# A change to a kernel

A Trainium2 kernel in Tile for eight cores. Each change is traced through the code before it is run; then its result is given, and at the end why.

## The inputs

From the reference program:

~~~python
kernel_name = 'mk_sandwich_d1_jaxref_r8_552990'
~~~

The reference program's inputs, by name, type and shape, before any split over the cores:

~~~text
L0_attn_values: bfloat16 [8, 256, 128]
L0_attn_input_weights: bfloat16 [128, 128]
L0_attn_output_weight: bfloat16 [128, 128]
L0_ffn_centroids: bfloat16 [8, 128]
L0_ffn_ln_g: bfloat16 [8, 128]
L0_ffn_ln_b: bfloat16 [8, 128]
L0_ffn_W1: bfloat16 [8, 128, 512]
L0_ffn_b1: bfloat16 [8, 512]
L0_ffn_W2: bfloat16 [8, 512, 128]
L0_ffn_b2: bfloat16 [8, 128]
~~~

## The kernel

This version passes the check below.

~~~python
import math
import numpy as np
from concourse import bass, mybir
from concourse.libnrt import (
    PhysicalAddress,
    get_dma_mask_from_physical,
    logical_to_physical_core_id,
)
F32 = mybir.dt.float32
F16 = mybir.dt.float16
I32 = mybir.dt.int32
BF16 = mybir.dt.bfloat16
I16 = mybir.dt.int16
AF = mybir.ActivationFunctionType
OP = mybir.AluOpType
AX = mybir.AxisListType
ET = mybir.EngineType
EPS = 1e-5
CORES = ("core_a", "core_b", "hbm")
def input_shard_spec():
    return {"L0_attn_values": (CORES, None, None)}
GAIN = 16.0
def _attn_table():
    stds = np.array([1.0, 2.0, 4.0, 8.0])
    p = np.arange(128)[:, None]
    tab = np.zeros((128, 4, 257), np.float64)
    for j, s in enumerate(stds):
        even = 2 * (p - np.arange(128)[None, :]) + s
        odd = 2 * (p - np.arange(129)[None, :]) + 1 + s
        dist = np.concatenate([even, odd], axis=1)
        tab[:, j, :] = GAIN * np.exp(-0.5 * (dist / s) ** 2) / (s * math.sqrt(2.0 * math.pi))
    return tab.astype(np.float16).reshape(128, 4 * 257)
def kernel(tc, ins, outs):
    nc = tc.nc
    out = outs[0]
    v, s, g, pe = nc.vector, nc.scalar, nc.gpsimd, nc.tensor
    tab_d = nc.inline_tensor(_attn_table(), "gauss")
    engines = {ET.PE, ET.Activation, ET.DVE, ET.Pool, ET.SP}
    with (
        tc.sbuf_pool(name="c", bufs=1) as C,
        tc.psum_pool(name="ps", bufs=1) as PS,
        tc.manual_schedule(engines=engines),
    ):
        def sb(name, shape, dt=F32):
            return C.tile(shape, dt, name=name)
        def ps(name, bank, shape, dt=F32):
            return PS.tile(shape, dt, name=name, tag=f"b{bank}")
        x = sb("x", [128, 2, 128], BF16)
        nc.sync.dma_start(
            out=x[:].rearrange("p t d -> p (t d)"),
            in_=ins["L0_attn_values"][0].rearrange("(p t) d -> p (t d)", t=2),
        )
        win = sb("win", [128, 128], BF16)
        s.dma_start(out=win[:], in_=ins["L0_attn_input_weights"][:, :])
        tab = sb("tab", [128, 4, 257], F16)
        nc.sync.dma_start(out=tab[:].rearrange("p j c -> p (j c)"), in_=tab_d[:, :])
        wout = sb("wout", [128, 128], BF16)
        nc.sync.dma_start(out=wout[:], in_=ins["L0_attn_output_weight"][:, :])
        ones = sb("ones", [128, 128], BF16)
        v.memset(ones[:], 1.0)
        eps_t = {}
        for i, val in enumerate((EPS, EPS * EPS)):
            eps_t[val] = sb(f"eps{i}", [128, 1])
            v.memset(eps_t[val][:], val)
        prm = sb("prm", [128, 4, 128], BF16)
        v.memset(prm[:], 0.0)
        gep = sb("gep", [128, 2, 128], BF16)
        v.memset(gep[:], 0.0)
        b1 = sb("b1", [128, 512], BF16)
        v.memset(b1[:], 0.0)
        nc.sync.dma_start(out=prm[0:8, 1, :], in_=ins["L0_ffn_ln_g"][:, :])
        w1 = sb("w1", [128, 8, 512], BF16)
        w2 = sb("w2", [128, 8, 4, 128], BF16)
        w1d = ins["L0_ffn_W1"].rearrange("e d f -> d e f")
        w2d = ins["L0_ffn_W2"].rearrange("e (m c) d -> m e (c d)", c=4)
        for h in range(4):
            es = slice(2 * h, 2 * h + 2)
            nc.sync.dma_start(out=w1[:, es, :], in_=w1d[:, es, :])
        for h in range(4):
            es = slice(2 * h, 2 * h + 2)
            nc.sync.dma_start(out=w2[:, es].rearrange("m e c d -> m e (c d)"), in_=w2d[:, es, :])
        warm = sb("warm", [128, 1])
        s.activation(warm[:], ones[:, 0:1], AF.Abs_reciprocal_sqrt)
        ident = sb("ident", [128, 128], BF16)
        g.affine_select(ident[:], ones[:], [[-1, 128]], OP.is_equal, 0.0, base=0, channel_multiplier=1)
        ident16 = sb("ident16", [128, 128], F16)
        g.affine_select(ident16[:], ones[:], [[-1, 128]], OP.is_equal, 0.0, base=0, channel_multiplier=1)
        g.dma_start(out=prm[0:8, 0, :], in_=ins["L0_ffn_centroids"][:, :])
        g.dma_start(out=b1[0:8, :], in_=ins["L0_ffn_b1"][:, :])
        g.dma_start(out=prm[0:8, 2, :], in_=ins["L0_ffn_ln_b"][:, :])
        g.dma_start(out=prm[0:8, 3, :], in_=ins["L0_ffn_b2"][:, :])
        cmat = sb("cmat", [128, 128], BF16)
        g.tensor_scalar(cmat[:], ident[:], 1.0, -1.0 / 128, OP.mult, OP.add)
        tri = sb("tri", [128, 128], BF16)
        g.affine_select(tri[:], ones[:], [[1, 128]], OP.is_gt, 0.0, base=0, channel_multiplier=-1)
        base3 = sb("base3", [128, 2, 8], BF16)
        g.iota(base3[:], [[0, 2], [2, 8]], base=0, channel_multiplier=0, allow_small_or_imprecise_dtypes=True)
        first8 = sb("first8", [128, 2, 8])
        g.iota(first8[:], [[0, 2], [-1, 8]], base=8, channel_multiplier=0, allow_small_or_imprecise_dtypes=True)
        woutp = sb("woutp", [128, 128], BF16)
        g.tensor_copy(
            woutp[:].rearrange("o (j a e) -> o j a e", j=4, a=2),
            wout[:].rearrange("o (a j e) -> o j a e", a=2, j=4),
        )
        codeT = sb("codeT", [128, 4])
        g.iota(codeT[0:64, :], [[512, 4]], base=0, channel_multiplier=1, allow_small_or_imprecise_dtypes=True)
        g.iota(codeT[64:128, :], [[512, 4]], base=256, channel_multiplier=1, allow_small_or_imprecise_dtypes=True)
        code = sb("code", [128, 512], I16)
        g.iota(code[:].rearrange("p (a b) -> p a b", a=8), [[256, 8], [1, 64]], base=0, channel_multiplier=0)
        zj = ps("zj", 7, [128, 4, 128])
        def stats(src, name):
            st = sb(name, [128, 2, 3])
            v.bn_stats(st[:].rearrange("p a b -> p (a b)"), src)
            return st
        def rsqrt(st, name, mul=1.0, eps=EPS):
            r = sb(name, [128, 2])
            s.activation(r[:], st[:, :, 2], AF.Abs_reciprocal_sqrt, bias=eps_t[eps][:], scale=mul / 128)
            return r
        st1 = stats(x[:].rearrange("p t d -> p d t"), "st1")
        xm = sb("xm", [128, 2, 128], F16)
        for t in range(2):
            v.tensor_scalar(xm[:, t], x[:, t], st1[:, t, 1:2], 1.0 / GAIN, OP.subtract, OP.mult)
        r1 = rsqrt(st1, "r1")
        tpw = ps("tpw", 2, [128, 2, 128], BF16)
        pe.transpose(tpw[:, 0, :], win[:], ident[:])
        winT = sb("winT", [128, 128], BF16)
        s.activation(
            winT[:].rearrange("i (j a e) -> i j a e", j=4, a=2),
            tpw[:, 0, :].rearrange("i (a j e) -> i j a e", a=2, j=4),
            AF.Copy,
        )
        xnT = [sb(f"xnT{t}", [128, 128], F16) for t in range(2)]
        tpn = [ps(f"tpn{t}", t, [128, 128], F16) for t in range(2)]
        pe.transpose(tpn[0][:], xm[:, 0, :], ident16[:])
        pe.transpose(tpn[1][:], xm[:, 1, :], ident16[:])
        v.tensor_copy(xnT[0][:], tpn[0][:])
        s.copy(xnT[1][:], tpn[1][:])
        v_ps = [ps(f"v_ps{t}", 3 + t, [128, 128]) for t in range(2)]
        pe.matmul(v_ps[0][:], lhsT=xnT[0][:], rhs=winT[:], start=True, stop=True)
        cc_ps = ps("cc_ps", 1, [128, 5, 8])
        pe.matmul(cc_ps[:, 0, :], lhsT=prm[:, 0, :], rhs=ident[:, 0:8], start=True, stop=True)
        pe.matmul(v_ps[1][:], lhsT=xnT[1][:], rhs=winT[:], start=True, stop=True)
        cTr = sb("cTr", [128, 8], BF16)
        s.copy(cTr[:], cc_ps[:, 0, :])
        vh = [sb(f"vh{t}", [128, 128], F16) for t in range(2)]
        v.tensor_scalar(vh[0][:], v_ps[0][:], r1[:, 0:1], None, OP.mult)
        s.activation(vh[1][:], v_ps[1][:], AF.Copy, scale=r1[:, 1:2])
        pe.matmul(zj[:, 0, 0:8], lhsT=prm[:, 1, :], rhs=ident[:, 0:8], start=True, stop=True)
        pe.transpose(tpw[:, 1, :], woutp[:], ident[:])
        woutT = sb("woutT", [128, 128], BF16)
        s.copy(woutT[:], tpw[:, 1, :])
        pe.matmul(cc_ps[:, 1, :], lhsT=cmat[:], rhs=cTr[:], start=True, stop=True)
        cT = sb("cT", [128, 2, 8], BF16)
        v.tensor_copy(cT[:, 0, :], cc_ps[:, 1, :])
        v.tensor_tensor(cT[:, 1, :], cc_ps[:, 1, :], cT[:, 0, :], OP.subtract)
        gT = sb("gT", [128, 8])
        v.tensor_copy(gT[:], zj[:, 0, 0:8])
        w1g = sb("w1g", [128, 8, 512], BF16)
        def gain(e, eng, cs=slice(0, 512)):
            if eng is s:
                s.activation(w1g[:, e, cs], w1[:, e, cs], AF.Copy, scale=gT[:, e : e + 1])
            else:
                eng.tensor_scalar(w1g[:, e, cs], w1[:, e, cs], gT[:, e : e + 1], None, OP.mult)
        lo, hi = slice(0, 256), slice(256, 512)
        gain(3, g, lo)
        at_ps = [ps(f"at_ps{t}", 5 + t, [128, 128]) for t in range(2)]
        def mix(kb):
            for t in range(2):
                for j in range(4):
                    off = 0 if t == kb else (129 if kb == 0 else 128)
                    pe.matmul(
                        at_ps[t][32 * j : 32 * j + 32, :],
                        lhsT=vh[kb][:, 32 * j : 32 * j + 32],
                        rhs=tab[:, j, off : off + 128],
                        start=kb == 0, stop=kb == 1, tile_position=(0, 32 * j), skip_group_check=True,
                    )
        mix(0)
        mix(1)
        ah = [sb(f"ah{t}", [128, 128], F16) for t in range(2)]
        v.tensor_copy(ah[0][:], at_ps[0][:])
        s.copy(ah[1][:], at_ps[1][:])
        gain(1, s)
        w1gv = w1g[:].rearrange("d e (m c) -> d e c m", c=4)
        w1v = w1[:].rearrange("d e (m c) -> d e c m", c=4)
        b1v = b1[:].rearrange("e (m c) -> e c m", c=4)
        h_ps, hps = {}, {}
        def onehot(e, n):
            return ident[:, e : e + 1].to_broadcast([128, n])
        def bias_b(pair, chunks=(0, 1, 2, 3)):
            if chunks[0] > 0:
                pass
            elif pair < 3:
                hp = ps(f"h_ps{pair}", (3, 4, 2)[pair], [128, 4, 2, 64])
                h_ps[pair] = [hp[:, f] for f in range(4)]
                hps[pair] = hp
            else:
                hp = hps[3] = ps("h_ps3", 1, [128, 2, 2, 64])
                hp6 = hps[4] = ps("h_ps4", 6, [128, 2, 2, 64])
                h_ps[pair] = [hp[:, 0], hp[:, 1]] + [hp6[:, f] for f in range(2)]
            for f in chunks:
                pe.matmul(
                    h_ps[pair][f], lhsT=b1v[:, f, :],
                    rhs=ident[:, 2 * pair : 2 * pair + 2].unsqueeze(2).to_broadcast([128, 2, 64]),
                    start=f == 0 or (pair == 3 and f == 2), stop=False, skip_group_check=True,
                )
        def bias_l(pair, which=(0, 1)):
            for i in which:
                e = 2 * pair + i
                for f in range(4):
                    pe.matmul(
                        h_ps[pair][f][:, i], lhsT=w1v[:, e, f, :], rhs=bTh[:, e : e + 1].to_broadcast([128, 64]),
                        start=False, stop=False, skip_group_check=True,
                    )
        bias_b(0, (0, 1))
        for i in range(2):
            pe.matmul(cc_ps[:, 2, :], lhsT=woutp[:], rhs=cT[:, i, :], start=i == 0, stop=i == 1)
        wc = sb("wc", [128, 8], F16)
        v.tensor_copy(wc[:], cc_ps[:, 2, :])
        gain(0, v)
        a_ps = ps("a_ps", 0, [128, 2, 128])
        for t in range(2):
            pe.matmul(a_ps[:, t], lhsT=ah[t][:], rhs=woutT[:], start=True, stop=True)
        bias_b(0, (2, 3))
        l1_ps = ps("l1_ps", 5, [128, 2, 8])
        for t in range(2):
            for i in range(2):
                pe.matmul(l1_ps[:, t, :], lhsT=xnT[t][:], rhs=cT[:, i, :], start=i == 0, stop=i == 1)
        l2_ps = ps("l2_ps", 6, [128, 2, 8])
        for t in range(2):
            pe.matmul(l2_ps[:, t, :], lhsT=ah[t][:], rhs=wc[:], start=True, stop=True)
        pe.matmul(cc_ps[:, 4, :], lhsT=prm[:, 2, :], rhs=ident[:, 0:8], start=True, stop=True)
        l1 = sb("l1", [128, 2, 8])
        s.activation(l1[:], l1_ps[:], AF.Copy, scale=GAIN)
        l2 = sb("l2", [128, 2, 8])
        s.copy(l2[:], l2_ps[:])
        st2 = stats(a_ps[:].rearrange("p t d -> p d t"), "st2")
        bTh = sb("bTh", [128, 8], BF16)
        s.copy(bTh[:], cc_ps[:, 4, :])
        ra = rsqrt(st2, "ra")
        bT = sb("bT", [128, 8])
        s.copy(bT[:], cc_ps[:, 4, :])
        gain(2, v)
        gain(3, v, hi)
        gain(4, s)
        gain(6, s)
        bias_b(1)
        bias_l(0)
        bias_l(1)
        lg = sb("lg", [128, 2, 8])
        g.tensor_tensor(lg[:], l2[:], ra[:].unsqueeze(2).to_broadcast([128, 2, 8]), OP.mult)
        g.tensor_tensor(lg[:], lg[:], l1[:], OP.add)
        gain(5, g, lo)
        x2p = sb("x2p", [128, 2, 128])
        for t in range(2):
            v.scalar_tensor_tensor(x2p[:, t], a_ps[:, t], ra[:, t : t + 1], x[:, t], OP.mult, OP.add)
        mx = sb("mx", [128, 2])
        v.tensor_reduce(mx[:], lg[:], AX.X, OP.max)
        st3 = stats(x2p[:].rearrange("p t d -> p d t"), "st3")
        ge = gep[:, :, 0:8]
        v.tensor_tensor(ge, lg[:], mx[:].unsqueeze(2).to_broadcast([128, 2, 8]), OP.is_ge)
        bias_b(2)
        rk_ps = ps("rk_ps", 5, [128, 2, 8])
        pe.matmul(rk_ps[:], lhsT=ones[:], rhs=base3[:], start=True, stop=False, skip_group_check=True)
        pe.matmul(rk_ps[:, 0:2, :], lhsT=tri[:], rhs=ge, start=False, stop=False, skip_group_check=True)
        pe.matmul(rk_ps[:, 1, :], lhsT=ones[:, 0:128], rhs=ge[:, 0, :], start=False, stop=True, skip_group_check=True)
        cnt_ps = ps("cnt_ps", 1, [128, 8])
        for t in range(2):
            pe.matmul(cnt_ps[:], lhsT=ones[:, 0:128], rhs=ge[:, t, :], start=t == 0, stop=t == 1)
        rx = rsqrt(st3, "rx", 1.0 + EPS, EPS * EPS)
        cnt = sb("cnt", [128, 8])
        s.copy(cnt[:], cnt_ps[:])
        nm3 = sb("nm3", [128, 2])
        g.tensor_scalar(nm3[:], st3[:, :, 1], -1.0, 0.0, OP.mult, OP.add)
        tk = sb("tk", [128, 2, 128], BF16)
        xc = sb("xc", [128, 128])
        sl = sb("sl", [128, 2, 8])
        slot = sb("slot", [128, 2])
        v.tensor_scalar(xc[:], x2p[:, 0], st3[:, 0, 1:2], None, OP.subtract)
        for t in range(2):
            v.tensor_tensor_reduce(sl[:, t], rk_ps[:, t], ge[:, t], 1.0, 0.0, OP.mult, OP.add, slot[:, t : t + 1])
        s.activation(tk[:, 0], xc[:], AF.Copy, scale=rx[:, 0:1])
        g.tensor_scalar(tk[:, 1], x2p[:, 1], nm3[:, 1:2], rx[:, 1:2], OP.add, OP.mult)
        rt = rsqrt(st3, "rt")
        s16 = sb("s16", [128, 2], F16)
        s.copy(s16[:], slot[:])
        gain(5, s, hi)
        P = sb("P", [128, 2, 512], BF16)
        for cs in (lo, hi):
            for t in range(2):
                v.tensor_scalar(P[:, t, cs], code[:, cs], slot[:, t : t + 1], None, OP.is_equal)
        bias_l(2)
        bias_b(3)
        xs_ps = [ps(f"xs_ps{i}", 5 * i, [128, 4, 64]) for i in range(2)]
        def gather(i, t):
            pe.matmul(xs_ps[i][:].rearrange("p a b -> p (a b)"), lhsT=tk[:, t], rhs=P[:, t, 256 * i : 256 * i + 256], start=t == 0, stop=t == 1)
        gather(0, 0)
        gather(0, 1)
        for t in range(2):
            pe.matmul(zj[:, 2 + t], lhsT=gep[:, t, :], rhs=ident[:], start=t == 0, stop=True, skip_group_check=True)
        for t in range(2):
            pe.matmul(zj[:, t], lhsT=s16[:, t : t + 1].to_broadcast([128, 128]), rhs=ident16[:], start=False, stop=True, skip_group_check=True)
        gather(1, 0)
        gather(1, 1)
        bias_l(3)
        rowge = sb("rowge", [128, 512], F16)
        s.copy(rowge[:], zj[:].rearrange("p t n -> p (t n)"))
        row, geT = rowge[:, 0:256], rowge[:, 256:512]
        xs = sb("xs", [128, 8, 64], BF16)
        S = sb("S", [128, 4, 256], BF16)
        def scat(b, eng):
            eng.tensor_scalar(S[:, b], row, codeT[:, b : b + 1], None, OP.is_equal)
        tr = sb("tr", [128, 2, 128], BF16)
        for t in range(2):
            g.tensor_scalar(tr[:, t], x2p[:, t], nm3[:, t : t + 1], rt[:, t : t + 1], OP.add, OP.mult)
        scat(2, g)
        scat(3, g)
        for i in range(2):
            es = slice(2 * i, 2 * i + 2)
            v.tensor_copy(xs[:, es], xs_ps[0][:, es])
        v.tensor_copy(xs[:, 4:8], xs_ps[1][:])
        gain(7, v)
        scat(0, v)
        x2 = sb("x2", [128, 2, 128])
        mr = sb("mr", [128, 2])
        g.tensor_tensor(mr[:], st2[:, :, 1], ra[:], OP.mult)
        g.tensor_scalar(mr[:], mr[:], -1.0, 0.0, OP.mult, OP.add)
        for t in range(2):
            g.tensor_scalar(x2[:, t], x2p[:, t], mr[:, t : t + 1], 1.0, OP.add, OP.mult)
        h = sb("h", [128, 4, 4, 2, 64], BF16)
        y_ps = [ps(f"y_ps{i}", (0, 5, 3, 4)[i], [128, 128]) for i in range(4)]
        y = sb("y", [128, 4, 128], BF16)
        for e in range(8):
            if e == 6:
                for t in range(2):
                    pe.matmul(zj[:, t], lhsT=geT[:, 128 * t : 128 * t + 128], rhs=prm[:, 3, :], start=t == 0, stop=False, skip_group_check=True)
                for t in range(2):
                    pe.matmul(zj[:, t], lhsT=ident[:], rhs=tr[:, t], start=False, stop=False, skip_group_check=True)
            for f in range(4):
                pe.matmul(h_ps[e // 2][f][:, e % 2], lhsT=w1gv[:, e, f, :], rhs=xs[:, e, :], start=False, stop=True, skip_group_check=True)
        def h_src(b, lo, hi):
            if b < 3:
                return hps[b][:, lo:hi]
            return hps[3 + lo // 2][:]
        def relu_act(b, lo=0, hi=4):
            s.activation(h[:, b, lo:hi], h_src(b, lo, hi), AF.Relu)
        def relu_dve(b, lo=0, hi=4):
            v.tensor_scalar(h[:, b, lo:hi], h_src(b, lo, hi), 0.0, None, OP.max)
        relu_act(0)
        relu_dve(1)
        relu_act(2)
        relu_dve(3, 0, 2)
        full = sb("full", [128, 8])
        total = sb("total", [128, 1])
        flag = sb("flag", [128, 1], I32)
        v.scalar_tensor_tensor(full[:], cnt[:], 64.0, cnt[:], OP.is_gt, OP.add, accum_out=total[:])
        scat(1, v)
        v.tensor_scalar(flag[:], total[:], 256.0, None, OP.not_equal)
        relu_act(3, 2, 4)
        for b in range(4):
            for f in range(4):
                for i in range(2):
                    e = 2 * b + i
                    pe.matmul(
                        y_ps[b][64 * i : 64 * i + 64, :], lhsT=h[:, b, f, i, :], rhs=w2[:, e, f, :],
                        start=f == 0, stop=f == 3, tile_position=(0, 64 * i), skip_group_check=True,
                    )
        for b, copy in enumerate((s.copy, s.copy, s.copy, s.copy)):
            copy(y[:, b], y_ps[b][:])
        z_ps = zj[:, 0:2]
        for b in range(4):
            for t in range(2):
                pe.matmul(z_ps[:, t], lhsT=S[:, b, 128 * t : 128 * t + 128], rhs=y[:, b], start=False, stop=t == 1 and b == 3, skip_group_check=True)
        over = nc.values_load(flag[0:1, 0:1], engines=[ET.PE, ET.Activation, ET.DVE], min_val=0, max_val=1)
        with tc.If(over != 0):
            cand = sb("cand", [128, 2, 8])
            v.tensor_tensor(cand[:], ge, first8[:], OP.mult)
            top = sb("top", [128, 2])
            v.tensor_reduce(top[:], cand[:], AX.X, OP.max)
            one = sb("one", [128, 2, 8])
            v.tensor_tensor(one[:], cand[:], top[:].unsqueeze(2).to_broadcast([128, 2, 8]), OP.is_ge)
            xn_ps = ps("xnf_ps", 0, [128, 2, 128], BF16)
            for t in range(2):
                pe.transpose(xn_ps[:, t, :], tk[:, t, :], ident[:])
            xnf = sb("xnf", [128, 256], BF16)
            s.copy(xnf[:], xn_ps[:].rearrange("p t d -> p (t d)"))
            zf = sb("zf", [128, 2, 128])
            v.tensor_copy(zf[:], tr[:])
            for e in range(8):
                xg = sb(f"xg{e % 2}", [128, 256], BF16)
                s.activation(xg[:], xnf[:], AF.Identity, bias=bT[:, e : e + 1], scale=gT[:, e : e + 1])
                hf = sb(f"hf{e % 2}", [128, 4, 256], BF16)
                for k in range(2):
                    hf_ps = ps(f"hf_ps{e}{k}", 1 + k, [128, 2, 256])
                    for i in range(2):
                        f = 2 * k + i
                        pe.matmul(hf_ps[:, i], lhsT=b1v[:, f, :], rhs=onehot(e, 256), start=i == 0, stop=False, skip_group_check=True)
                        pe.matmul(hf_ps[:, i], lhsT=w1v[:, e, f, :], rhs=xg[:], start=False, stop=True, skip_group_check=True)
                    s.activation(hf[:, 2 * k : 2 * k + 2], hf_ps[:], AF.Relu)
                yf_ps = ps(f"yf_ps{e}", 3, [128, 2, 128])
                for t in range(2):
                    pe.matmul(yf_ps[:, t], lhsT=onehot(e, 128), rhs=prm[:, 3, :], start=t == 0, stop=False, skip_group_check=True)
                    for f in range(4):
                        pe.matmul(yf_ps[:, t], lhsT=hf[:, f, 128 * t : 128 * t + 128], rhs=w2[:, e, f, :], start=False, stop=f == 3, skip_group_check=True)
                for t in range(2):
                    v.scalar_tensor_tensor(zf[:, t], yf_ps[:, t], one[:, t, e : e + 1], zf[:, t], OP.mult, OP.add)
            v.tensor_copy(z_ps[:], zf[:])
        st4 = stats(z_ps[:].rearrange("p t d -> p d t"), "st4")
        rz = rsqrt(st4, "rz")
        u = sb("u", [128, 2, 128])
        res = sb("res", [128, 2, 128], BF16)
        for t in range(2):
            v.tensor_scalar(u[:, t], z_ps[:, t], st4[:, t, 1:2], None, OP.subtract)
        for t in range(2):
            v.scalar_tensor_tensor(res[:, t], u[:, t], rz[:, t : t + 1], x2[:, t], OP.mult, OP.add)
        recv = [C.tile([128, n, 256], BF16, name=f"recv{i}") for i, n in enumerate((3, 4))]
        first = (1, 4, 8)
        outv = out.rearrange("r (p t) d -> p r (t d)", t=2)
        mine = res[:].rearrange("p t d -> p (t d)")
        s.dma_start(out=outv[:, 0], in_=mine)
        with tc.collective(replica_groups=[list(range(8))], shared_outs=[r[:] for r in recv], sems=2) as coll:
            for arm in tc.SwitchCoreId([ET.Pool, ET.SP], n=512):
                rank = arm.logical % 8
                root = logical_to_physical_core_id(arm.logical - rank, arm.node_id_4 & 1, trn_type="TRN2")
                if rank == 0:
                    coll.wait_entry_barrier(synchronizes=[r[:] for r in recv])
                    for i, got in enumerate(coll.sems):
                        inc = 0
                        for r in range(first[i], first[i + 1]):
                            src = logical_to_physical_core_id(arm.logical + r, arm.node_id_4 & 1, trn_type="TRN2")
                            inc += bin(get_dma_mask_from_physical(src, arm.pa.phys)).count("1")
                        coll.wait_inc(got, inc, acquire=[recv[i][:]])
                    for i in range(2):
                        nc.sync.dma_start(out=outv[:, first[i] : first[i + 1]], in_=recv[i][:])
                else:
                    i = int(rank >= first[1])
                    dst = PhysicalAddress.from_phys(root)
                    coll.remote_dma(
                        recv[i][:, rank - first[i]], mine,
                        remote_sem=coll.sems[i], pid=dst.pnc, routing_id=dst.rid,
                        dma_engine_mask=get_dma_mask_from_physical(arm.pa.phys, root),
                    )
~~~

## The check

Each version is built for the chip and then run in the instruction-level simulator with its race detector on. The run must end, and the outputs must be finite and agree with the reference within bounds. A version can fail by a data race, a semaphore race, a deadlock, NaN or inf, wrong values, a read of memory that it has not written, or a refusal by the build. The simulator fills memory that was never written with NaN and refuses most reads of bytes that still belong to an earlier tile. Tile gives a tile its slot at its first write; tiles of one tag take their slots in the order in which the code first writes them, while other ready work may be reordered; a deadlock over slots is found when the kernel is built.

## Change 1, to the kernel above

~~~diff
--- before.py
+++ after.py
@@ -68,6 +68,7 @@
         v.memset(gep[:], 0.0)
         b1 = sb("b1", [128, 512], BF16)
         v.memset(b1[:], 0.0)
+        s.dma_start(out=b1[0:8, :], in_=ins["L0_ffn_b1"][:, :])
         nc.sync.dma_start(out=prm[0:8, 1, :], in_=ins["L0_ffn_ln_g"][:, :])
         w1 = sb("w1", [128, 8, 512], BF16)
         w2 = sb("w2", [128, 8, 4, 128], BF16)
@@ -86,7 +87,6 @@
         ident16 = sb("ident16", [128, 128], F16)
         g.affine_select(ident16[:], ones[:], [[-1, 128]], OP.is_equal, 0.0, base=0, channel_multiplier=1)
         g.dma_start(out=prm[0:8, 0, :], in_=ins["L0_ffn_centroids"][:, :])
-        g.dma_start(out=b1[0:8, :], in_=ins["L0_ffn_b1"][:, :])
         g.dma_start(out=prm[0:8, 2, :], in_=ins["L0_ffn_ln_b"][:, :])
         g.dma_start(out=prm[0:8, 3, :], in_=ins["L0_ffn_b2"][:, :])
         cmat = sb("cmat", [128, 128], BF16)
@@ -135,52 +135,6 @@
         pe.transpose(tpn[1][:], xm[:, 1, :], ident16[:])
         v.tensor_copy(xnT[0][:], tpn[0][:])
         s.copy(xnT[1][:], tpn[1][:])
-        v_ps = [ps(f"v_ps{t}", 3 + t, [128, 128]) for t in range(2)]
-        pe.matmul(v_ps[0][:], lhsT=xnT[0][:], rhs=winT[:], start=True, stop=True)
-        cc_ps = ps("cc_ps", 1, [128, 5, 8])
-        pe.matmul(cc_ps[:, 0, :], lhsT=prm[:, 0, :], rhs=ident[:, 0:8], start=True, stop=True)
-        pe.matmul(v_ps[1][:], lhsT=xnT[1][:], rhs=winT[:], start=True, stop=True)
-        cTr = sb("cTr", [128, 8], BF16)
-        s.copy(cTr[:], cc_ps[:, 0, :])
-        vh = [sb(f"vh{t}", [128, 128], F16) for t in range(2)]
-        v.tensor_scalar(vh[0][:], v_ps[0][:], r1[:, 0:1], None, OP.mult)
-        s.activation(vh[1][:], v_ps[1][:], AF.Copy, scale=r1[:, 1:2])
-        pe.matmul(zj[:, 0, 0:8], lhsT=prm[:, 1, :], rhs=ident[:, 0:8], start=True, stop=True)
-        pe.transpose(tpw[:, 1, :], woutp[:], ident[:])
-        woutT = sb("woutT", [128, 128], BF16)
-        s.copy(woutT[:], tpw[:, 1, :])
-        pe.matmul(cc_ps[:, 1, :], lhsT=cmat[:], rhs=cTr[:], start=True, stop=True)
-        cT = sb("cT", [128, 2, 8], BF16)
-        v.tensor_copy(cT[:, 0, :], cc_ps[:, 1, :])
-        v.tensor_tensor(cT[:, 1, :], cc_ps[:, 1, :], cT[:, 0, :], OP.subtract)
-        gT = sb("gT", [128, 8])
-        v.tensor_copy(gT[:], zj[:, 0, 0:8])
-        w1g = sb("w1g", [128, 8, 512], BF16)
-        def gain(e, eng, cs=slice(0, 512)):
-            if eng is s:
-                s.activation(w1g[:, e, cs], w1[:, e, cs], AF.Copy, scale=gT[:, e : e + 1])
-            else:
-                eng.tensor_scalar(w1g[:, e, cs], w1[:, e, cs], gT[:, e : e + 1], None, OP.mult)
-        lo, hi = slice(0, 256), slice(256, 512)
-        gain(3, g, lo)
-        at_ps = [ps(f"at_ps{t}", 5 + t, [128, 128]) for t in range(2)]
-        def mix(kb):
-            for t in range(2):
-                for j in range(4):
-                    off = 0 if t == kb else (129 if kb == 0 else 128)
-                    pe.matmul(
-                        at_ps[t][32 * j : 32 * j + 32, :],
-                        lhsT=vh[kb][:, 32 * j : 32 * j + 32],
-                        rhs=tab[:, j, off : off + 128],
-                        start=kb == 0, stop=kb == 1, tile_position=(0, 32 * j), skip_group_check=True,
-                    )
-        mix(0)
-        mix(1)
-        ah = [sb(f"ah{t}", [128, 128], F16) for t in range(2)]
-        v.tensor_copy(ah[0][:], at_ps[0][:])
-        s.copy(ah[1][:], at_ps[1][:])
-        gain(1, s)
-        w1gv = w1g[:].rearrange("d e (m c) -> d e c m", c=4)
         w1v = w1[:].rearrange("d e (m c) -> d e c m", c=4)
         b1v = b1[:].rearrange("e (m c) -> e c m", c=4)
         h_ps, hps = {}, {}
@@ -203,6 +157,55 @@
                     rhs=ident[:, 2 * pair : 2 * pair + 2].unsqueeze(2).to_broadcast([128, 2, 64]),
                     start=f == 0 or (pair == 3 and f == 2), stop=False, skip_group_check=True,
                 )
+        bias_b(0)
+        v_ps = [ps(f"v_ps{t}", 6 * t, [128, 128]) for t in range(2)]
+        pe.matmul(v_ps[0][:], lhsT=xnT[0][:], rhs=winT[:], start=True, stop=True)
+        cc_ps = ps("cc_ps", 1, [128, 5, 8])
+        pe.matmul(cc_ps[:, 0, :], lhsT=prm[:, 0, :], rhs=ident[:, 0:8], start=True, stop=True)
+        pe.matmul(v_ps[1][:], lhsT=xnT[1][:], rhs=winT[:], start=True, stop=True)
+        cTr = sb("cTr", [128, 8], BF16)
+        s.copy(cTr[:], cc_ps[:, 0, :])
+        vh = [sb(f"vh{t}", [128, 128], F16) for t in range(2)]
+        v.tensor_scalar(vh[0][:], v_ps[0][:], r1[:, 0:1], None, OP.mult)
+        s.activation(vh[1][:], v_ps[1][:], AF.Copy, scale=r1[:, 1:2])
+        pe.matmul(zj[:, 0, 0:8], lhsT=prm[:, 1, :], rhs=ident[:, 0:8], start=True, stop=True)
+        bias_b(1, (0,))
+        pe.transpose(tpw[:, 1, :], woutp[:], ident[:])
+        woutT = sb("woutT", [128, 128], BF16)
+        s.copy(woutT[:], tpw[:, 1, :])
+        pe.matmul(cc_ps[:, 1, :], lhsT=cmat[:], rhs=cTr[:], start=True, stop=True)
+        bias_b(1, (1,))
+        cT = sb("cT", [128, 2, 8], BF16)
+        v.tensor_copy(cT[:, 0, :], cc_ps[:, 1, :])
+        v.tensor_tensor(cT[:, 1, :], cc_ps[:, 1, :], cT[:, 0, :], OP.subtract)
+        gT = sb("gT", [128, 8])
+        v.tensor_copy(gT[:], zj[:, 0, 0:8])
+        w1g = sb("w1g", [128, 8, 512], BF16)
+        def gain(e, eng, cs=slice(0, 512)):
+            if eng is s:
+                s.activation(w1g[:, e, cs], w1[:, e, cs], AF.Copy, scale=gT[:, e : e + 1])
+            else:
+                eng.tensor_scalar(w1g[:, e, cs], w1[:, e, cs], gT[:, e : e + 1], None, OP.mult)
+        w1gv = w1g[:].rearrange("d e (m c) -> d e c m", c=4)
+        lo, hi = slice(0, 256), slice(256, 512)
+        gain(3, g, lo)
+        at_ps = [ps(f"at_ps{t}", 5 + t, [128, 128]) for t in range(2)]
+        def mix(kb):
+            for t in range(2):
+                for j in range(4):
+                    off = 0 if t == kb else (129 if kb == 0 else 128)
+                    pe.matmul(
+                        at_ps[t][32 * j : 32 * j + 32, :],
+                        lhsT=vh[kb][:, 32 * j : 32 * j + 32],
+                        rhs=tab[:, j, off : off + 128],
+                        start=kb == 0, stop=kb == 1, tile_position=(0, 32 * j), skip_group_check=True,
+                    )
+        mix(0)
+        mix(1)
+        ah = [sb(f"ah{t}", [128, 128], F16) for t in range(2)]
+        v.tensor_copy(ah[0][:], at_ps[0][:])
+        s.copy(ah[1][:], at_ps[1][:])
+        gain(1, s)
         def bias_l(pair, which=(0, 1)):
             for i in which:
                 e = 2 * pair + i
@@ -211,7 +214,7 @@
                         h_ps[pair][f][:, i], lhsT=w1v[:, e, f, :], rhs=bTh[:, e : e + 1].to_broadcast([128, 64]),
                         start=False, stop=False, skip_group_check=True,
                     )
-        bias_b(0, (0, 1))
+        bias_b(1, (2, 3))
         for i in range(2):
             pe.matmul(cc_ps[:, 2, :], lhsT=woutp[:], rhs=cT[:, i, :], start=i == 0, stop=i == 1)
         wc = sb("wc", [128, 8], F16)
@@ -220,7 +223,7 @@
         a_ps = ps("a_ps", 0, [128, 2, 128])
         for t in range(2):
             pe.matmul(a_ps[:, t], lhsT=ah[t][:], rhs=woutT[:], start=True, stop=True)
-        bias_b(0, (2, 3))
+        bias_b(2, (0, 1))
         l1_ps = ps("l1_ps", 5, [128, 2, 8])
         for t in range(2):
             for i in range(2):
@@ -243,7 +246,7 @@
         gain(3, v, hi)
         gain(4, s)
         gain(6, s)
-        bias_b(1)
+        bias_b(2, (2, 3))
         bias_l(0)
         bias_l(1)
         lg = sb("lg", [128, 2, 8])
@@ -258,17 +261,17 @@
         st3 = stats(x2p[:].rearrange("p t d -> p d t"), "st3")
         ge = gep[:, :, 0:8]
         v.tensor_tensor(ge, lg[:], mx[:].unsqueeze(2).to_broadcast([128, 2, 8]), OP.is_ge)
-        bias_b(2)
-        rk_ps = ps("rk_ps", 5, [128, 2, 8])
-        pe.matmul(rk_ps[:], lhsT=ones[:], rhs=base3[:], start=True, stop=False, skip_group_check=True)
+        bias_b(3)
+        bias_l(2, (0,))
+        rk_ps = ps("rk_ps", 5, [128, 3, 8])
+        pe.matmul(rk_ps[:, 0:2], lhsT=ones[:], rhs=base3[:], start=True, stop=False, skip_group_check=True)
         pe.matmul(rk_ps[:, 0:2, :], lhsT=tri[:], rhs=ge, start=False, stop=False, skip_group_check=True)
         pe.matmul(rk_ps[:, 1, :], lhsT=ones[:, 0:128], rhs=ge[:, 0, :], start=False, stop=True, skip_group_check=True)
-        cnt_ps = ps("cnt_ps", 1, [128, 8])
-        for t in range(2):
-            pe.matmul(cnt_ps[:], lhsT=ones[:, 0:128], rhs=ge[:, t, :], start=t == 0, stop=t == 1)
+        for t in range(2):
+            pe.matmul(rk_ps[:, 2], lhsT=ones[:], rhs=ge[:, t, :], start=False, stop=t == 1, skip_group_check=True)
+        for t in range(2):
+            pe.matmul(zj[:, 2 + t], lhsT=gep[:, t, :], rhs=ident[:], start=t == 0, stop=True, skip_group_check=True)
         rx = rsqrt(st3, "rx", 1.0 + EPS, EPS * EPS)
-        cnt = sb("cnt", [128, 8])
-        s.copy(cnt[:], cnt_ps[:])
         nm3 = sb("nm3", [128, 2])
         g.tensor_scalar(nm3[:], st3[:, :, 1], -1.0, 0.0, OP.mult, OP.add)
         tk = sb("tk", [128, 2, 128], BF16)
@@ -280,35 +283,34 @@
             v.tensor_tensor_reduce(sl[:, t], rk_ps[:, t], ge[:, t], 1.0, 0.0, OP.mult, OP.add, slot[:, t : t + 1])
         s.activation(tk[:, 0], xc[:], AF.Copy, scale=rx[:, 0:1])
         g.tensor_scalar(tk[:, 1], x2p[:, 1], nm3[:, 1:2], rx[:, 1:2], OP.add, OP.mult)
-        rt = rsqrt(st3, "rt")
         s16 = sb("s16", [128, 2], F16)
         s.copy(s16[:], slot[:])
-        gain(5, s, hi)
+        geT = sb("geT", [128, 256], BF16)
+        s.copy(geT[:], zj[:, 2:4].rearrange("p t n -> p (t n)"))
+        rt = rsqrt(st3, "rt")
+        cnt = sb("cnt", [128, 8])
+        s.copy(cnt[:], rk_ps[:, 2])
         P = sb("P", [128, 2, 512], BF16)
         for cs in (lo, hi):
             for t in range(2):
                 v.tensor_scalar(P[:, t, cs], code[:, cs], slot[:, t : t + 1], None, OP.is_equal)
-        bias_l(2)
-        bias_b(3)
+        bias_l(2, (1,))
+        bias_l(3, (0,))
         xs_ps = [ps(f"xs_ps{i}", 5 * i, [128, 4, 64]) for i in range(2)]
         def gather(i, t):
             pe.matmul(xs_ps[i][:].rearrange("p a b -> p (a b)"), lhsT=tk[:, t], rhs=P[:, t, 256 * i : 256 * i + 256], start=t == 0, stop=t == 1)
         gather(0, 0)
         gather(0, 1)
-        for t in range(2):
-            pe.matmul(zj[:, 2 + t], lhsT=gep[:, t, :], rhs=ident[:], start=t == 0, stop=True, skip_group_check=True)
+        bias_l(3, (1,))
         for t in range(2):
             pe.matmul(zj[:, t], lhsT=s16[:, t : t + 1].to_broadcast([128, 128]), rhs=ident16[:], start=False, stop=True, skip_group_check=True)
         gather(1, 0)
         gather(1, 1)
-        bias_l(3)
-        rowge = sb("rowge", [128, 512], F16)
-        s.copy(rowge[:], zj[:].rearrange("p t n -> p (t n)"))
-        row, geT = rowge[:, 0:256], rowge[:, 256:512]
+        row = sb("row", [128, 256], F16)
         xs = sb("xs", [128, 8, 64], BF16)
         S = sb("S", [128, 4, 256], BF16)
         def scat(b, eng):
-            eng.tensor_scalar(S[:, b], row, codeT[:, b : b + 1], None, OP.is_equal)
+            eng.tensor_scalar(S[:, b], row[:], codeT[:, b : b + 1], None, OP.is_equal)
         tr = sb("tr", [128, 2, 128], BF16)
         for t in range(2):
             g.tensor_scalar(tr[:, t], x2p[:, t], nm3[:, t : t + 1], rt[:, t : t + 1], OP.add, OP.mult)
@@ -316,10 +318,12 @@
         scat(3, g)
         for i in range(2):
             es = slice(2 * i, 2 * i + 2)
-            v.tensor_copy(xs[:, es], xs_ps[0][:, es])
-        v.tensor_copy(xs[:, 4:8], xs_ps[1][:])
+            s.copy(xs[:, es], xs_ps[0][:, es])
+        s.copy(row[:], zj[:, 0:2].rearrange("p t n -> p (t n)"))
         gain(7, v)
-        scat(0, v)
+        gain(5, v, hi)
+        for i in range(2):
+            v.tensor_copy(xs[:, 4 + 2 * i : 6 + 2 * i], xs_ps[1][:, 2 * i : 2 * i + 2])
         x2 = sb("x2", [128, 2, 128])
         mr = sb("mr", [128, 2])
         g.tensor_tensor(mr[:], st2[:, :, 1], ra[:], OP.mult)
@@ -353,6 +357,7 @@
         total = sb("total", [128, 1])
         flag = sb("flag", [128, 1], I32)
         v.scalar_tensor_tensor(full[:], cnt[:], 64.0, cnt[:], OP.is_gt, OP.add, accum_out=total[:])
+        scat(0, v)
         scat(1, v)
         v.tensor_scalar(flag[:], total[:], 256.0, None, OP.not_equal)
         relu_act(3, 2, 4)
~~~

### Trace

1. The diff, hunk by hunk.
- `b1[0:8, :]` is loaded by `s.dma_start` just after `v.memset(b1[:], 0.0)`, and the later load from `g` is removed.
- The projection block moves below `bias_b`. `bias_b(0)` precedes it, `v_ps` moves from banks 3 and 4 to banks 0 and 6, and `bias_b(1, (0,))` and `bias_b(1, (1,))` are interleaved.
- `bias_b(1, (2, 3))`, `bias_b(2, (0, 1))` and `bias_b(2, (2, 3))` replace later calls (banks 4 and 2).
- `bias_b(3)` (banks 1 and 6) and `bias_l(2, (0,))` come before `rk_ps`. `rk_ps` in bank 5 becomes `[128, 3, 8]` and holds the counts, so `cnt_ps` disappears. The `gep` transposes into `zj[:, 2:4]` move up.
- `geT` becomes its own BF16 tile, `cnt` reads `rk_ps[:, 2]`, and `gain(5, s, hi)` is removed.
- `bias_l(3)` is split around the gathers. `rowge` is replaced by a tile `row`, `[128, 256]` F16, which `scat` reads.
- The `xs` copies from bank 0 move to ScalarE, followed by `s.copy(row[:], ...)`. `gain(5, v, hi)` is added, and `scat(0, v)` leaves this place.
- `scat(0, v)` reappears before `scat(1, v)`.

2. The `b1` load. The memset covers all 128 partitions, and the DMA then writes partitions 0 to 7 of the same tile. Both are accesses of one tile, so the overlap gives a write-after-write dependency. The first reader is now `bias_b(0)`, written later than both. A copy between equal dtypes is legal from the ACT queue. This closes.

3. Are names defined before use? `bias_b` uses `h_ps`, `hps`, `b1v` and `ident`, all earlier. `bias_l` uses `bTh` when called, and the first call follows `s.copy(bTh[:], cc_ps[:, 4, :])`. `w1gv` follows the new `w1g`. `gain` is defined before `gain(3, g, lo)`. All names resolve.

4. PSUM tags by bank, in order of first write.
- Bank 0 begins with `tpn0`, `v_ps0`, `a_ps`, `xs_ps0`. `tpn0` is read into `xnT[0]`, which the matmul into `v_ps0` itself needs, so the slot frees first. `v_ps0` is read into `vh[0]`, which `mix(0)` needs before `a_ps`.
- Bank 6: `v_ps1`, `at_ps1`, `l2_ps`, `h_ps4`. `mix(0)` writes `at_ps[1]`, while `vh[1]` comes from `v_ps[1]` earlier. `l2_ps` is read by `s.copy(l2[:], l2_ps[:])`, before `bias_b(3)`.
- Bank 2 begins with `tpw`, then `h_ps2`. The last read of `tpw` is `s.copy(woutT[:], tpw[:, 1, :])`, before `bias_b(2, (0, 1))`.
- Bank 1 begins with `tpn1`, `cc_ps`, `h_ps3`. The last readers of `cc_ps` are `bTh` and `bT`, both before `bias_b(3)`.
- Banks 3 and 4 now begin with `h_ps0` and `h_ps1`. No tag order contains a wait on a later instruction.

5. Do the split `bias_b` calls allocate once? For pair 1, `chunks` is `(0,)`, then `(1,)`, then `(2, 3)`. Only the first has `chunks[0] == 0` and creates the tile. The others take `pass`. Chunk 0 has `start=True`, and chunks 1 to 3 have `start=False`, so they find their bits clear and overwrite. Pair 2 with `(0, 1)` and `(2, 3)` behaves alike. Correct.

6. `rk_ps` with three rows. The `base3` matmul has `start=True` and writes columns 0 to 15. The Trainium skill's PSUM page says the first matmul clears the written bits of the whole 2 KiB bank over the quadrants written. Columns 16 to 23 are therefore clear: the count matmul for t=0 overwrites, and t=1 adds. `cnt` reads `rk_ps[:, 2]` after both. The sums are the former counts.

7. `zj` in bank 7. `gT` reads `zj[:, 0, 0:8]` long before the `gep` transposes. The t=0 transpose clears the bank's bits and writes row 2, and t=1 writes row 3. The `s16` matmuls with `start=False` write rows 0 and 1 on clear bits and overwrite. `geT` is copied by ScalarE from rows 2 and 3. At e == 6, `start=t == 0` clears the bank again, after `row` and `geT` were taken. BF16 holds the 0/1 values exactly. The values are sound.

8. Gains. Expert 5 needs both halves of `w1g`: `gain(5, g, lo)` remains, and `gain(5, v, hi)` is written before the loop over `e` that reads it. Expert 7 is likewise covered. The `xs` copies cover 0:2 and 2:4 on ScalarE, then 4:6 and 6:8 on VectorE. All eight are written.

9. `row`, a new name: who writes it before the first read? The new lines in order are `row = sb("row", [128, 256], F16)`, the definition of `scat`, the two `g.tensor_scalar(tr[:, t], ...)`, then the unchanged `scat(2, g)` and `scat(3, g)`, then the `xs` copies, and only then `s.copy(row[:], zj[:, 0:2]...)`. Before the change, `s.copy(rowge[:], ...)` stood above `scat`. The diff's last `scat` hunk has `scat(3, g)` as context above the added copy, so the two GpSimd calls were not moved.

10. Could deferral of `scat` rescue it? `scat` is a plain function that issues `eng.tensor_scalar(S[:, b], row[:], ...)` when called, so b=2 and b=3 are issued while `row` has had no write. Dependencies are recorded from accesses already traced, so neither read gets a read-after-write edge to the later copy. The later copy is instead held behind the two reads as write-after-read.

11. What do those reads meet? `row` comes from pool `C` with its own name as tag, and Tile gives a slot at the first write, which has not yet happened. The bytes belong to no written `row` tile: in the simulator they are never written, holding NaN. If the build took the read, `S[:, 2]` and `S[:, 3]` would come from `is_equal` on that fill. `scat(0, v)` and `scat(1, v)` do follow the write and are sound.

12. Weighing. Steps 2 to 8 close. Step 9 is certain on every schedule, since it follows from the written order and not from timing: GpSimd reads `row` before its only write. The read of unwritten memory is met before any wrong combine result reaches `z_ps`. A refusal at the build because a tile without a slot is read is a lesser possibility. The forecast is a failure by a read of memory that was never written.

Verdict before the run: it reads memory that it has not written, or goes out of bounds (chance of passing: 3 in 100).

### Result

The version read memory that it had not written, or went out of bounds.

~~~text
concourse.bass_interp.WorkerFailure: Worker process crashed during simulation: 1 (exit code 1), 2 (exit code 1), 3 (exit code 1), 4 (exit code 1), 5 (exit code 1), 6 (exit code 1), 7 (exit code 1), 8 (exit code 1)
Worker 1 raised RuntimeError: Attempt to read data for sbuf tensor row_365 (id: 65) accessed memory that's uninitialized
(The other workers' errors are in this exception's `raised`, and on stderr.)
~~~

## Trying a fix

Steps 9 to 11 found this fault: `row_365` is the tile `row`, read by `scat(2, g)` and `scat(3, g)` before its only write, `s.copy(row[:], ...)`. A repair must write those two calls after that copy; moving the calls keeps the change's ScalarE order.

~~~diff
--- before.py
+++ after.py
@@ -315,10 +315,10 @@
         for t in range(2):
             g.tensor_scalar(tr[:, t], x2p[:, t], nm3[:, t : t + 1], rt[:, t : t + 1], OP.add, OP.mult)
-        scat(2, g)
-        scat(3, g)
         for i in range(2):
             es = slice(2 * i, 2 * i + 2)
             s.copy(xs[:, es], xs_ps[0][:, es])
         s.copy(row[:], zj[:, 0:2].rearrange("p t n -> p (t n)"))
+        scat(2, g)
+        scat(3, g)
         gain(7, v)
         gain(5, v, hi)
~~~

All four `scat` calls then follow the write of `row`, so each waits for the copy. GpSimd keeps its own order, and the copy depends only on the `s16` matmuls, so no cycle of waits arises. No tile or space is added. The remaining risk is a second fault hidden so far, in the shared `rk_ps` bank or the bits of `zj`; both recount correctly, so a pass is expected. Chance of passing: 91 in 100.

The patched version passed the check.

The pass confirms that the moved calls suffice, under the simulator only, as the patched version was not run on a chip. The patch cures the fault and keeps the rest of the change. The forecast's "the copy depends only on the `s16` matmuls" is false: on ScalarE it also stands behind the two `xs` copies, which need the first gathers. No cycle follows. Raising the copy above `scat(2, g)` would be another place to mend, at the cost of the new ScalarE order.

## Why change 1 failed

The rule is that Tile takes dependencies from the accesses already traced, so a read written above the only write of its tile gets no edge from it. Before the change `s.copy(rowge[:], ...)` stood above every `scat`, which protected these lines. A chip would be harmed as well: the reads would compare whatever bytes lie there with `codeT`, and two of the four blocks that combine `y` into `z_ps` would be wrong (not run).

The trace in hindsight. The forecast was right, and by the true cause. Step 9 decided it, and steps 10 and 11 hold with it. The run settles the doubt in step 12 whether "a refusal at the build" would come first: the build went through and the simulation raised the error. Step 9 misnames its hunk: the diff's last `scat` hunk is the one that adds `scat(0, v)` above `scat(1, v)`, and `scat(3, g)` is context in the hunk before it; the order that step 9 gives is right. The `is_equal` on the fill in step 11 was not reached, because the simulator stopped at the read. The pass of the patched version agrees with steps 4, 6 and 7 on the banks, the counts and `zj`.

To carry over. When a change splits a copied tile into new tiles and moves the copy down, check each reader that stayed as context, helper calls included, against the new place of the write.
